# A change to a kernel

A Trainium2 kernel in raw Bass. Each change is traced through the code before it is run; then its result is given, and at the end why.

## The inputs

From the reference program:

~~~python
kernel_name = 'mk_cond_resid_d2_seqx_r2_b4e9fa'
~~~

The reference program's inputs, by name, type and shape:

~~~text
x: float32 [8, 512, 512]
cond_256: float32 [8, 128]
mask_SxS_bk1: bool [512, 512]
L0_cond_Wq: float32 [512, 512]
L0_cond_Wk: float32 [512, 512]
L0_cond_Wv: float32 [512, 512]
L0_cond_Wo: float32 [512, 512]
L0_cond_rms_scale: float32 [512]
L0_cond_Wc: float32 [1024, 128]
L0_cond_bc: float32 [1024]
L1_cond_q_right: float32 [4, 128]
L1_cond_spectral_gate: float32 [1, 1, 1, 128]
~~~

## The kernel

This version passes the check below. Parts that the changes do not touch are left out, as marked.

~~~python
from contextlib import ExitStack
import concourse.bass as bass
from concourse import mybir
ALU = mybir.AluOpType
ACT = mybir.ActivationFunctionType
AX_X = mybir.AxisListType.X
F32 = mybir.dt.float32
F32R = mybir.dt.float32r
BF16 = mybir.dt.bfloat16
U8 = mybir.dt.uint8
P = 128
B, S, E = 8, 512, 512
H, D = 16, 32
C = 128
KC = E // P
TC = S // P
HG = P // D
NG = H // HG
HALF = S // 2
STEPS = 2 * NG
TILES = 2 * HG
MASKED = 1e30
QSCALE = -float(D) ** -0.5
RMS_EPS, NORM_EPS = 1e-6, 1e-8
def f32(ap):
    return ap.bitcast(F32)
def projections(nc, xT, wT, scr, wo_hi, wo_lo):
    with ExitStack() as ctx:
        def sb(name, shape, dt):
            return ctx.enter_context(nc.sbuf_tensor(name, shape, dt))
        def sem(name):
            return ctx.enter_context(nc.semaphore(name))
# ... lines 33 to 41 left out
        proj = ctx.enter_context(nc.psum_tensor("proj", [P, 4, 512], F32))
        w_in = [sem(f"w_in{i}") for i in range(2)]
        x_in = [sem(f"x_in{i}") for i in range(2)]
# ... lines 45 to 51 left out
        VT, QKT = TC, 2 * NG
        TASKS = VT + QKT
        W_ORDER = (2, 0, 1, 3)
        block = ctx.enter_context(nc.Block())
        @block.sync
        def _(sp):
            def load_x(b, p):
                sp.dma_start(x_raw[:, p], xT[b].rearrange("(k p) t -> p k t", p=P)).then_inc(x_in[p], 16)
            def load_w(n):
                sp.dma_start(w_raw[:, n % 2], wT[W_ORDER[n]].rearrange("(k p) e -> p k e", p=P)).then_inc(w_in[n % 2], 16)
            load_w(0)
            load_x(0, 0)
            load_w(1)
            load_x(1, 1)
            for n in (2, 3):
                sp.wait_ge(w_lo_ready, n - 1)
                load_w(n)
            def store_v(b, c):
                sp.wait_ge(v_copied, VT * b + c + 1)
                sp.dma_start(scr["v"][b, c], v_out[:, c, :]).then_inc(v_stored[c], 16)
            def store_qk(b, which, g):
                j = g
                sp.wait_ge(qk_lo_ready, QKT * b + NG * which + g + 1)
                to = scr["qk"[which]][b * NG + g]
                sp.dma_start(to[0], f32(qk_hi[:, j, :])).then_inc(qk_stored[j], 16)
                sp.dma_start(to[1], f32(qk_lo[:, j, :])).then_inc(qk_stored[j], 16)
            def batch(b, p, more):
                for c in range(TC):
                    store_v(b, c)
                if more:
                    sp.wait_ge(x_lo_ready, b + 1)
                    load_x(b + 2, p)
                for which in range(2):
                    for g in range(NG):
                        store_qk(b, which, g)
            with sp.Fori(0, B - 3, 2) as b:
                batch(b, 0, True)
                batch(b + 1, 1, True)
            batch(B - 2, 0, False)
            batch(B - 1, 1, False)
            for j in range(4):
                sp.wait_ge(v_stored[j], 16 * B)
                sp.wait_ge(qk_stored[j], 16 * 4 * B)
        @block.scalar
        def _(act):
            def split_w(n):
                act.wait_ge(w_in[n % 2], 16 * (n // 2 + 1))
                act.activation(w_hi[W_ORDER[n]][:, :, :], w_raw[:, n % 2], ACT.Copy).then_inc(w_hi_ready, 1)
            def split_x(b, p):
                act.wait_ge(x_in[p], 8 * (b - p) + 16)
                if not (isinstance(b, int) and b < 2):
                    act.wait_ge(projected, TASKS * (b - 1))
                act.activation(x_hi[:, p], x_raw[:, p], ACT.Copy).then_inc(x_hi_ready, 1)
            def batch(b, p, more, first=False):
                for c in range(VT):
                    act.wait_ge(projected, TASKS * b + c + 1)
                    if not first:
                        act.wait_ge(v_stored[c], 16 * b)
                    act.activation(v_out[:, c, :], proj[:, c, :], ACT.Copy).then_inc(v_copied, 1)
                for m in range(QKT):
                    act.wait_ge(projected, TASKS * b + VT + m + 1)
                    if not (first and m < 4):
                        act.wait_ge(qk_stored[m % 4], 64 * b + 32 * (m // 4))
                    act.activation(qk_hi[:, m % 4, :], proj[:, m % 4, :], ACT.Copy,
                                   scale=QSCALE if m < NG else 1.0).then_inc(qk_hi_ready, 1)
                    if m == 1 and more:
                        split_x(b + 1, 1 - p)
            split_w(0)
            split_x(0, 0)
            for n in (1, 2, 3):
                split_w(n)
            batch(0, 0, True, first=True)
            with act.Fori(1, B - 2, 2) as b:
                batch(b, 1, True)
                batch(b + 1, 0, True)
            batch(B - 1, 1, False)
        @block.vector
        def _(dve):
            def split_w(n):
                dve.wait_ge(w_hi_ready, n + 1)
                dve.tensor_tensor(w_lo[W_ORDER[n]][:, :, :], w_raw[:, n % 2], f32(w_hi[W_ORDER[n]][:, :, :]),
                                  ALU.subtract).then_inc(w_lo_ready, 1)
            def split_x(b, p):
                dve.wait_ge(x_hi_ready, b + 1)
                dve.tensor_tensor(x_lo[:, p], x_raw[:, p], f32(x_hi[:, p]), ALU.subtract).then_inc(x_lo_ready, 1)
            def batch(b, p, more):
                for m in range(QKT):
                    dve.wait_ge(qk_hi_ready, QKT * b + m + 1)
                    dve.scalar_tensor_tensor(qk_lo[:, m % 4, :], proj[:, m % 4, :], QSCALE if m < NG else 1.0,
                                             f32(qk_hi[:, m % 4, :]), ALU.mult, ALU.subtract).then_inc(qk_lo_ready, 1)
                    if m == 1 and more:
                        split_x(b + 1, 1 - p)
            split_w(0)
            split_x(0, 0)
            for n in (1, 2, 3):
                split_w(n)
            with dve.Fori(0, B - 3, 2) as b:
                batch(b, 0, True)
                batch(b + 1, 1, True)
            batch(B - 2, 0, True)
            batch(B - 1, 1, False)
        @block.tensor
        def _(pe):
            def passes(out, hi, lo, other_hi, other_lo):
                for k in range(KC):
                    pe.matmul(out, hi(k), other_hi(k), start=(k == 0), stop=False)
                    pe.matmul(out, hi(k), other_lo(k), start=False, stop=False)
                    last = pe.matmul(out, lo(k), other_hi(k), start=False, stop=(k == KC - 1))
                last.then_inc(projected, 1)
            def batch(b, p, first=False):
                for c in range(VT):
                    if c == 0:
                        pe.wait_ge(x_lo_ready, b + 1)
                    if first:
                        pe.wait_ge(w_lo_ready, 1)
                    else:
                        pe.wait_ge(qk_lo_ready, QKT * b - 4 + c + 1)
                    t = slice(c * P, (c + 1) * P)
                    passes(proj[:, c, :], lambda k: x_hi[:, p, k, t], lambda k: x_lo[:, p, k, t],
                           lambda k: w_hi[2][:, k, :], lambda k: w_lo[2][:, k, :])
                for m in range(QKT):
                    if m < 4:
                        pe.wait_ge(v_copied, VT * b + m + 1)
                    else:
                        pe.wait_ge(qk_lo_ready, QKT * b + m - 3)
                    w = m // NG
                    if first and m % NG == 0:
                        pe.wait_ge(w_lo_ready, 2 + w)
                    e = slice((m % NG) * P, (m % NG + 1) * P)
                    passes(proj[:, m % 4, :], lambda k: w_hi[w][:, k, e], lambda k: w_lo[w][:, k, e],
                           lambda k: x_hi[:, p, k, :], lambda k: x_lo[:, p, k, :])
            batch(0, 0, first=True)
            with pe.Fori(1, B - 2, 2) as b:
                batch(b, 1)
                batch(b + 1, 0)
            batch(B - 1, 1)
def constants(nc, mask, condT, cond, wcT, bc, rms_scale, q_right, gate, mod_scr, mask_bias, rot, ident):
    with ExitStack() as ctx:
        def sb(name, shape, dt=F32):
            return ctx.enter_context(nc.sbuf_tensor(name, shape, dt))
        def sem(name):
            return ctx.enter_context(nc.semaphore(name))
# ... lines 194 to 210 left out
        mod = sb("mod", [B, 2 * E])
        mod2 = sb("mod2", [B, 2 * E])
        quat = sb("quat", [P, 12, C])
        square = sb("square", [P, 12, C])
# ... lines 215 to 223 left out
        mod_ps = ctx.enter_context(nc.psum_tensor("mod_ps", [P, 3, 512], F32))
# ... lines 225 to 231 left out
        inv_ready = sem("inv_ready")
        unit_ready = sem("unit_ready")
        mod_stored = sem("mod_stored")
        LOADS = 10
        block = ctx.enter_context(nc.Block())
        @block.sync
        def _(sp):
            def rows(ap, n):
                return ap.partition_broadcast(n)
            sp.dma_start(cT[:, :], condT).then_inc(loaded, 16)
            sp.dma_start(wc[:, :], wcT).then_inc(loaded, 16)
            sp.dma_start(mask_words[:, :, :], mask.rearrange("(c p) t -> p c t", p=P)).then_inc(loaded, 16)
            sp.dma_start(quat[:, 0:8, :], rows(cond, P)).then_inc(loaded, 16)
            sp.dma_start(quat[:, 8:12, :], rows(q_right, P)).then_inc(loaded, 16)
            sp.dma_start(gate_b[:, :], rows(gate, P)).then_inc(loaded, 16)
            sp.dma_start(bc8[:, :], rows(bc, B)).then_inc(loaded, 16)
            sp.dma_start(rms8[:, :], rows(rms_scale, B)).then_inc(loaded, 16)
            sp.wait_ge(mod_ready, 1)
            sp.dma_start(mod_scr, mod2[:, :]).then_inc(mod_stored, 16)
            sp.wait_ge(mod_stored, 16)
        @block.scalar
        def _(act):
            act.wait_ge(loaded, 16 * 8)
            act.activation(c_exp[:, :], cT[:, :], ACT.Exp, scale=-1.0).then_inc(act_step, 1)
        @block.tensor
        def _(pe):
            pe.wait_ge(silu_ready, 1)
            for h in range(2):
                pe.matmul(mod_ps[0:B, h, :], c_silu[:, :], wc[:, h * E:(h + 1) * E],
                          start=True, stop=True).then_inc(mod_matmul, 1)
            pe.wait_ge(nan_ready, 1)
            pe.matmul(mod_ps[0:B, 2, 0:1], ones8[:, :], nan_part[:, :], start=True, stop=True).then_inc(mod_matmul, 1)
# ... lines 264 to 344 left out
def attention(nc, x, scr, mod_scr, out, mask_bias, rot, ident, wo_hi, wo_lo):
    with ExitStack() as ctx:
        def sb(name, shape, dt=F32):
            return ctx.enter_context(nc.sbuf_tensor(name, shape, dt))
        def ps(name, shape):
            return ctx.enter_context(nc.psum_tensor(name, shape, F32))
        def sem(name):
            return ctx.enter_context(nc.semaphore(name))
        q_rows = sb("q_rows", [P, 2, HG, S], F32R)
        k_rows = sb("k_rows", [P, 2, HG, S], F32R)
        v_sb = sb("v_sb", [P, 2, TC, E], F32)
        probs = sb("probs", [P, 2, TILES, S])
        den = sb("den", [P, 2, TILES])
        least = sb("least", [P, 2, TILES])
        inv_den = sb("inv_den", [P, 2, HG, D])
        scale_T = sb("scale_T", [P, HALF])
        probs_T = sb("probs_T", [P, HG, TC, HALF])
        o_T = sb("o_T", [P, 2, HALF])
        o_hi = sb("o_hi", [P, 2, NG, S], F32R)
        o_lo = sb("o_lo", [P, 2, NG, S], F32R)
        mod = sb("mod_b", [P, 2, 2 * E])
        x_c = sb("x_c", [P, 2, E])
        x_s = sb("x_s", [P, 2, E])
        scaled = sb("scaled", [P, E])
        junk = sb("junk", [P, E])
# ... lines 370 to 372 left out
        neg_half = sb("neg_half2", [P, 1])
        mix = sb("mix", [P, 4, E])
        acc = sb("acc", [P, 2, E])
        score_ps = ps("score_ps", [P, 2, 512])
        prob_ps = ps("prob_ps", [P, 2, 512])
        value_ps = ps("value_ps", [P, 512])
        scale_ps = ps("scale_ps", [P, 512])
        y_ps = ps("y_ps", [P, 2, 512])
        q_in = [sem(f"q_in{i}") for i in range(2)]
        k_in = [sem(f"k_in{i}") for i in range(2)]
        v_in = [sem(f"v_in{i}") for i in range(2)]
        mod_in = [sem(f"mod_in{i}") for i in range(2)]
        x_in = [sem(f"xc_in{i}") for i in range(2)]
        stored = [sem(f"stored{i}") for i in range(2)]
        scores = sem("scores")
        masked = sem("masked")
        exped = sem("exped")
        inverted = sem("inverted")
        turned = sem("turned")
        out_act, out_dve = sem("out_act"), sem("out_dve")
        scale_turned = sem("scale_turned")
        scale_out = sem("scale_out")
        valued = sem("valued")
        o_scaled = sem("o_scaled")
# ... lines 397 to 400 left out
        scaled_ready = sem("scaled_ready")
        shifted = sem("shifted")
# ... lines 403 to 407 left out
        rotated = sem("rotated")
        BY_ACT = (0, 2, 4, 6, 7)
        BY_DVE = tuple(r for r in range(TILES) if r not in BY_ACT)
# ... lines 411 to 415 left out
        def take_waits(eng):
            eng.sem_inc(passed, 1)
        def known(v, least_value):
            return isinstance(v, int) and v < least_value
        block = ctx.enter_context(nc.Block())
        @block.sync
        def _(sp):
            def load_unit(u, g):
                p = g % 2
                if not known(u, 2):
                    sp.wait_ge(scores, TILES * 2 * (u - 1))
                for r in range(4):
                    rows = slice(r * D, (r + 1) * D)
                    sp.dma_start(f32(q_rows[rows, p]),
                                 scr["q"][u, r % 2].rearrange("(i d) t -> d i t", d=D)).then_inc(q_in[p], 16)
                    sp.dma_start(f32(k_rows[rows, p]),
                                 scr["k"][u, r // 2].rearrange("(i d) t -> d i t", d=D)).then_inc(k_in[p], 16)
            def load_v(b, p):
                if not known(b, 2):
                    sp.wait_ge(valued, STEPS * (b - 1))
                sp.dma_start(v_sb[:, p], scr["v"][b].rearrange("c p e -> p c e")).then_inc(v_in[p], 16)
            def load_mod(b, p):
                if not known(b, 2):
                    sp.wait_ge(summed, TC * (b - 1))
                sp.dma_start(mod[:, p], mod_scr[b].partition_broadcast(P)).then_inc(mod_in[p], 16)
            def load_x(b, c):
                if not (known(b, 1) and c < 2):
                    sp.wait_ge(shifted, TC * b + c - 1)
                sp.dma_start(x_c[:, c % 2], x[b, c * P:(c + 1) * P, :]).then_inc(x_in[c % 2], 16)
            def store(b, c):
                sp.wait_ge(rotated, TC * b + c + 1)
                sp.dma_start(out[b, c * P:(c + 1) * P, :], acc[:, c % 2]).then_inc(stored[c % 2], 16)
            def batch(b, p, first=False, last=False):
                for g in range(NG):
                    if not (last and g >= NG - 2):
                        load_unit(NG * b + g + 2, g)
                    if g == 0 and not last:
                        load_v(b + 1, 1 - p)
                    if g == 1:
                        load_mod(b, p)
                    if not first:
                        load_x(b - 1, g)
                        if g > 0:
                            store(b - 1, g - 1)
                if not first:
                    store(b - 1, TC - 1)
            load_unit(0, 0)
            load_v(0, 0)
            load_unit(1, 1)
            batch(0, 0, first=True)
            batch(1, 1)
            with sp.Fori(2, B - 3, 2) as b:
                batch(b, 0)
                batch(b + 1, 1)
            batch(B - 2, 0)
            batch(B - 1, 1, last=True)
            for c in range(TC):
                load_x(B - 1, c)
                store(B - 1, c)
            for j in range(2):
                sp.wait_ge(stored[j], 16 * TC * B // 2)
        @block.tensor
        def _(pe):
            def score(b, s, r):
# ... lines 480 to 482 left out
                    seen = 32 * (NG * b + g - p) + 64
                    pe.wait_ge(q_in[p], seen)
                    pe.wait_ge(k_in[p], seen)
                if not (known(n, 1) and r < 2):
                    pe.wait_ge(masked, TILES * n + r - 1)
                c = 2 * half + r % 2
                pe.matmul(score_ps[:, r % 2, :], q_rows[:, p, i, c * P:(c + 1) * P], k_rows[:, p, i, :],
                          start=True, stop=True).then_inc(scores, 1)
            def turn(n, s, r):
                if r % 2 == 0:
                    pe.wait_ge(exped, TILES * n + r + 2)
                if not (known(n, 1) and r < 2):
                    if r < 2:
                        moved_out(pe, n - 1, TILES - 2 + r)
                    else:
                        moved_out(pe, n, r - 2)
                for j in range(2):
                    for c in range(2):
                        key = (2 * (r % 2) + j) * P
                        last = pe.transpose(prob_ps[:, r % 2, j * HALF + c * P:j * HALF + (c + 1) * P],
                                            probs[:, s % 2, r // 2 * 2 + c, key:key + P], ident[:, :])
                last.then_inc(turned, 1)
            def value(n, g, p, bv):
                if g == 0 and bv is not None:
                    pe.wait_ge(v_in[p], 8 * (bv - p) + 16)
                pe.wait_ge(out_act, len(BY_ACT) * (n + 1))
                pe.wait_ge(out_dve, len(BY_DVE) * (n + 1))
                if not known(n, 1):
                    pe.wait_ge(o_scaled, n)
                for j in range(TC):
                    for i in range(HG):
                        h = HG * g + i
                        last = pe.matmul(value_ps[i * D:(i + 1) * D, 0:HALF], v_sb[:, p, j, h * D:(h + 1) * D],
                                         probs_T[:, i, j, :], start=(j == 0), stop=(j == TC - 1))
                last.then_inc(valued, 1)
            def turn_scale(n):
                pe.wait_ge(inverted, n + 1)
                if not known(n, 1):
                    pe.wait_ge(scale_out, n)
                for c in range(2):
                    last = pe.transpose(scale_ps[:, c * P:(c + 1) * P],
                                        inv_den[:, c].rearrange("p i d -> p (i d)"), ident[:, :])
                last.then_inc(scale_turned, 1)
            def project(b, p, c, k):
                if k == 0:
                    pe.wait_ge(o_ready, STEPS * b + STEPS - 1 + c // 2)
                    if not (known(b, 1) and c < 2):
                        pe.wait_ge(scaled_ready, TC * b + c - 1)
                t = slice(c * P, (c + 1) * P)
                y = y_ps[:, c % 2, :]
                pe.matmul(y, o_hi[:, p, k, t], wo_hi[:, k, :], start=(k == 0), stop=False)
                pe.matmul(y, o_hi[:, p, k, t], wo_lo[:, k, :], start=False, stop=False)
                last = pe.matmul(y, o_lo[:, p, k, t], wo_hi[:, k, :], start=False, stop=(k == KC - 1))
                if k == KC - 1:
                    last.then_inc(y_ready, 1)
            def batch(b, p, first=False, last=False):
                for s in range(STEPS):
                    n = STEPS * b + s
                    ahead = None if last and s == STEPS - 1 else (b, s + 1) if s < STEPS - 1 else (b + 1, 0)
                    for r in range(TILES):
                        if ahead:
                            score(*ahead, r)
                        if r % 2 == 0 and s % 2 == 1 and not first:
                            project(b - 1, 1 - p, s // 2, r // 2)
                        if r == 1 and not (first and s == 0):
                            if s:
                                value(n - 1, (s - 1) // 2, p, b if s == 1 else None)
                            else:
                                value(n - 1, NG - 1, 1 - p, None)
                        if r >= 1:
                            turn(n, s, r - 1)
                        if r == 5:
                            turn_scale(n)
                    turn(n, s, TILES - 1)
            for r in range(TILES):
# ... lines 558 to 562 left out
                batch(b + 1, 1)
            batch(B - 2, 0)
            batch(B - 1, 1, last=True)
            value(STEPS * B - 1, NG - 1, 1, None)
            for c in range(TC):
                for k in range(KC):
                    project(B - 1, 1, c, k)
        @block.vector
        def _(dve):
            def mask(n, s, r):
                dve.wait_ge(scores, TILES * n + r + 1)
                if not known(n, 2):
                    dve.wait_ge(turned, TILES * (n - 2) + r // 2 * 2 + 2)
                take_waits(dve)
                c = 2 * (s % 2) + r % 2
                dve.tensor_tensor_reduce(probs[:, s % 2, r, :], score_ps[:, r % 2, :], mask_bias[:, c, :], 1.0, 3e38,
                                         ALU.add, ALU.min, least[:, s % 2, r:r + 1]).then_inc(masked, 1)
            def invert(n, s):
                dve.wait_ge(exped, TILES * (n + 1))
                if not known(n, 1):
                    dve.wait_ge(scale_turned, n)
                dve.reciprocal(inv_den[:, :, :, :],
                               den[:, s % 2].rearrange("p (i c) -> p c i", c=2).unsqueeze(3).to_broadcast([P, 2, HG, D])
                               ).then_inc(inverted, 1)
            def move_out(n, r):
                dve.wait_ge(turned, TILES * n + r + 1)
                if not known(n, 1):
                    dve.wait_ge(valued, n)
                dve.tensor_copy(probs_T[:, r // 2, 2 * (r % 2):2 * (r % 2) + 2, :],
                                prob_ps[:, r % 2, :].rearrange("p (j t) -> p j t", j=2)).then_inc(out_dve, 1)
            def scale(n, s):
                dve.wait_ge(valued, n + 1)
                dve.wait_ge(scale_out, n + 1)
                if not known(n, 2):
                    dve.wait_ge(o_ready, n - 1)
                dve.tensor_tensor(o_T[:, s % 2], value_ps[:, 0:HALF], scale_T[:, :], ALU.mult).then_inc(o_scaled, 1)
            def rescale(b, p, c):
                m = TC * b + c
                if c == 0:
                    dve.wait_ge(mod_in[p], 8 * (b - p) + 16)
                dve.wait_ge(squared, m + 1)
                if not known(m, 1):
                    dve.wait_ge(summed, m)
                dve.tensor_tensor(scaled[:, :], y_ps[:, c % 2, :], mod[:, p, E:], ALU.mult).then_inc(scaled_ready, 1)
            def residual(b, c):
                m = TC * b + c
                dve.wait_ge(scaled_ready, m + 1)
                dve.wait_ge(rstd_ready, m + 1)
                dve.wait_ge(shifted, m + 1)
                dve.scalar_tensor_tensor(x_s[:, c % 2], scaled[:, :], rstd[:, c % 2:c % 2 + 1], x_s[:, c % 2],
                                         ALU.mult, ALU.add).then_inc(summed, 1)
            def batch(b, p, first=False, last=False):
                for s in range(STEPS):
                    n = STEPS * b + s
                    for r in range(TILES):
                        if not (last and s == STEPS - 1):
                            mask(n + 1, s + 1, r)
                        if r == 1:
                            invert(n, s)
                        if r == 3 and not (first and s == 0):
                            scale(n - 1, s - 1)
                        if r >= 1 and r - 1 in BY_DVE:
                            move_out(n, r - 1)
                        if not first and s > 0 and s % 2 == 0 and r == 2:
                            rescale(b - 1, 1 - p, s // 2 - 1)
                        if not first and s > 0 and s % 2 == 0 and r == 6:
                            residual(b - 1, s // 2 - 1)
                    if TILES - 1 in BY_DVE:
                        move_out(n, TILES - 1)
                if not first:
                    rescale(b - 1, 1 - p, TC - 1)
                    residual(b - 1, TC - 1)
            for r in range(TILES):
                mask(0, 0, r)
            batch(0, 0, first=True)
# ... lines 638 to 640 left out
                batch(b + 1, 1)
            batch(B - 2, 0)
            batch(B - 1, 1, last=True)
            scale(STEPS * B - 1, STEPS - 1)
            for c in range(TC):
                rescale(B - 1, 1, c)
                residual(B - 1, c)
        @block.scalar
        def _(act):
            def exp(n, s, r):
                act.wait_ge(masked, TILES * n + r + 1)
                if r == 0 and not known(n, 2):
                    act.wait_ge(inverted, n - 1)
                act.activation(probs[:, s % 2, r, :], probs[:, s % 2, r, :], ACT.Exp, bias=least[:, s % 2, r:r + 1],
                               scale=-1.0, accum_out=den[:, s % 2, r:r + 1]).then_inc(exped, 1)
            def move_out(n, r):
                act.wait_ge(turned, TILES * n + r + 1)
                if not known(n, 1):
                    act.wait_ge(valued, n)
                act.activation(probs_T[:, r // 2, 2 * (r % 2):2 * (r % 2) + 2, :],
                               prob_ps[:, r % 2, :].rearrange("p (j t) -> p j t", j=2), ACT.Copy).then_inc(out_act, 1)
            def scale_out_(n):
                act.wait_ge(scale_turned, n + 1)
                if not known(n, 1):
                    act.wait_ge(o_scaled, n)
                act.activation(scale_T[:, :], scale_ps[:, 0:HALF], ACT.Copy).then_inc(scale_out, 1)
            def square(b, c):
                m = TC * b + c
                act.wait_ge(y_ready, m + 1)
                if not known(m, 1):
                    act.wait_ge(squared, m)
                if not known(m, 2):
                    act.wait_ge(mean_ready, m - 1)
                act.activation(junk[:, :], y_ps[:, c % 2, :], ACT.Square,
                               accum_out=sum_sq[:, c % 2:c % 2 + 1]).then_inc(squared, 1)
            def batch(b, p, first=False, last=False):
                for s in range(STEPS):
                    n = STEPS * b + s
                    for r in range(TILES):
                        if not (last and s == STEPS - 1):
                            exp(n + 1, s + 1, r)
                        if r >= 1 and r - 1 in BY_ACT:
                            move_out(n, r - 1)
                        if r == 7:
                            scale_out_(n)
                        if not first and s > 0 and s % 2 == 0 and r == 0:
                            square(b - 1, s // 2 - 1)
                    if TILES - 1 in BY_ACT:
                        move_out(n, TILES - 1)
                if not first:
                    square(b - 1, TC - 1)
            for r in range(TILES):
                exp(0, 0, r)
            batch(0, 0, first=True)
            batch(1, 1)
            with act.Fori(2, B - 3, 2) as b:
                batch(b, 0)
                batch(b + 1, 1)
            batch(B - 2, 0)
            batch(B - 1, 1, last=True)
            for c in range(TC):
                square(B - 1, c)
        @block.gpsimd
        def _(pool):
            def split(b, p, s):
                n = STEPS * b + s
                g, half = s // 2, s % 2
                t = slice(half * HALF, (half + 1) * HALF)
                if s == 0 and not known(b, 2):
                    pool.wait_ge(y_ready, TC * (b - 1))
                pool.wait_ge(o_scaled, n + 1)
                take_waits(pool)
                pool.tensor_copy(o_hi[:, p, g, t], o_T[:, s % 2]).then_inc(o_hi_ready, 1)
                pool.wait_ge(o_hi_ready, n + 1)
                pool.tensor_tensor(o_lo[:, p, g, t], o_T[:, s % 2], f32(o_hi[:, p, g, t]),
                                   ALU.subtract).then_inc(o_ready, 1)
            def shift(b, p, c):
                m = TC * b + c
                if c == 0:
                    pool.wait_ge(mod_in[p], 8 * (b - p) + 16)
                pool.wait_ge(x_in[c % 2], 16 * (2 * b + c // 2 + 1))
                if not known(m, 2):
                    pool.wait_ge(rotated, m - 1)
                pool.tensor_tensor(x_s[:, c % 2], x_c[:, c % 2], mod[:, p, 0:E], ALU.add).then_inc(shifted, 1)
            def rms(b, c):
                m = TC * b + c
                pool.wait_ge(squared, m + 1)
                take_waits(pool)
                pool.tensor_scalar(mean_sq[:, c % 2:c % 2 + 1], sum_sq[:, c % 2:c % 2 + 1], 1.0 / E, RMS_EPS,
                                   ALU.mult, ALU.add).then_inc(mean_ready, 1)
                pool.wait_ge(mean_ready, m + 1)
                if not known(m, 2):
                    pool.wait_ge(summed, m - 1)
                pool.tensor_tensor(rstd[:, c % 2:c % 2 + 1], mean_sq[:, c % 2:c % 2 + 1], neg_half[:, :],
                                   ALU.pow).then_inc(rstd_ready, 1)
            def rotate(b, c):
                m = TC * b + c
                pool.wait_ge(summed, m + 1)
                if not known(m, 2):
                    pool.wait_ge(stored[c % 2], 16 * (2 * b + c // 2))
                if not known(m, 1):
                    pool.wait_ge(rotated, m)
                for j in range(4):
                    pool.tensor_tensor(mix[:, j, :].rearrange("p (i d) -> p i d", i=4), rot[:, j],
                                       x_s[:, c % 2, j * C:(j + 1) * C].unsqueeze(1).to_broadcast([P, 4, C]),
                                       ALU.mult).then_inc(mixing, 1)
                pool.wait_ge(mixing, 4 * m + 4)
                pool.tensor_tensor(mix[:, 0:2, :], mix[:, 0:2, :], mix[:, 2:4, :], ALU.add).then_inc(paired, 1)
                pool.wait_ge(paired, m + 1)
                pool.tensor_tensor(acc[:, c % 2], mix[:, 0, :], mix[:, 1, :], ALU.add).then_inc(rotated, 1)
            def batch(b, p, first=False):
                for s in range(STEPS):
                    if s == 0:
                        if not first:
                            split(b - 1, 1 - p, STEPS - 1)
                    else:
                        split(b, p, s - 1)
                    if not first:
                        c = s // 2
                        if s % 2 == 0:
                            shift(b - 1, 1 - p, c)
                            if c > 0:
                                rms(b - 1, c - 1)
                        elif c > 0:
                            rotate(b - 1, c - 1)
                if not first:
                    rms(b - 1, TC - 1)
                    rotate(b - 1, TC - 1)
            pool.memset(neg_half[:, :], -0.5).then_inc(half_set, 1)
            pool.wait_ge(half_set, 1)
            batch(0, 0, first=True)
# ... lines 772 to 774 left out
                batch(b + 1, 1)
            batch(B - 2, 0)
            batch(B - 1, 1)
            split(B - 1, 1, STEPS - 1)
            for c in range(TC):
                shift(B - 1, 1, c)
                rms(B - 1, c)
                rotate(B - 1, c)
def program(nc, x, xT, cond, condT, mask, wT, rms_scale, wcT, bc, q_right, gate, out):
    scr = {n: nc.dram_tensor(f"{n}_scratch", (B * NG, 2, P, S), F32, kind="Internal").ap() for n in "qk"}
    scr["v"] = nc.dram_tensor("v_scratch", (B, TC, P, E), F32, kind="Internal").ap()
    mod_scr = nc.dram_tensor("mod_scratch", (B, 2 * E), F32, kind="Internal").ap()
    with ExitStack() as ctx:
        wo_hi = ctx.enter_context(nc.sbuf_tensor("wo_hi", [P, KC, E], F32R))
        wo_lo = ctx.enter_context(nc.sbuf_tensor("wo_lo", [P, KC, E], F32R))
        mask_bias = ctx.enter_context(nc.sbuf_tensor("mask_bias", [P, TC, S], BF16))
        rot = ctx.enter_context(nc.sbuf_tensor("rot", [P, 4, 4, C], F32))
        ident = ctx.enter_context(nc.sbuf_tensor("ident", [P, P], F32))
# ... lines 793 to 795 left out
def kernel(**inputs):
# ... lines 797 to 819 left out
    dram = {n: nc.dram_tensor(f"in_{n}", a.shape, mybir.dt.from_np(a.dtype), kind="ExternalInput").ap()
            for n, a in arrays.items()}
    out = nc.dram_tensor("out_0", (B, S, E), F32, kind="ExternalOutput").ap()
# ... lines 823 to 828 left out
~~~

## The check

Each version is built for the chip and then run in the instruction-level simulator with its race detector on. The run must end, and the outputs must be finite and agree with the reference within bounds. A version can fail by a data race, a semaphore race, a deadlock, NaN or inf, wrong values, a read of memory that it has not written, or a refusal by the build. The simulator fills memory that was never written with NaN and refuses most reads of bytes that still belong to an earlier tile.

## Change 1, to the kernel above

~~~diff
--- before.py
+++ after.py
@@ -356,14 +356,14 @@
         probs = sb("probs", [P, 2, TILES, S])
         den = sb("den", [P, 2, TILES])
         least = sb("least", [P, 2, TILES])
+        inv_sum = sb("inv_sum", [P, 2, HG])
         inv_den = sb("inv_den", [P, 2, HG, D])
         scale_T = sb("scale_T", [P, HALF])
-        probs_T = sb("probs_T", [P, HG, TC, HALF])
+        probs_T = sb("probs_T", [P, 2, HG, TC, HALF])
         o_T = sb("o_T", [P, 2, HALF])
         o_hi = sb("o_hi", [P, 2, NG, S], F32R)
         o_lo = sb("o_lo", [P, 2, NG, S], F32R)
         mod = sb("mod_b", [P, 2, 2 * E])
-        x_c = sb("x_c", [P, 2, E])
         x_s = sb("x_s", [P, 2, E])
         scaled = sb("scaled", [P, E])
         junk = sb("junk", [P, E])
@@ -373,11 +373,11 @@
         neg_half = sb("neg_half2", [P, 1])
         mix = sb("mix", [P, 4, E])
         acc = sb("acc", [P, 2, E])
-        score_ps = ps("score_ps", [P, 2, 512])
+        score_ps = ps("score_ps", [P, 4, 512])
         prob_ps = ps("prob_ps", [P, 2, 512])
-        value_ps = ps("value_ps", [P, 512])
-        scale_ps = ps("scale_ps", [P, 512])
-        y_ps = ps("y_ps", [P, 2, 512])
+        out_ps = ps("out_ps", [P, 2, HALF])
+        value_ps, scale_ps = out_ps[:, 0, :], out_ps[:, 1, :]
+        y_ps = ps("y_ps", [P, 512])
         q_in = [sem(f"q_in{i}") for i in range(2)]
         k_in = [sem(f"k_in{i}") for i in range(2)]
         v_in = [sem(f"v_in{i}") for i in range(2)]
@@ -387,6 +387,7 @@
         scores = sem("scores")
         masked = sem("masked")
         exped = sem("exped")
+        inv_ready = sem("inv_ready2")
         inverted = sem("inverted")
         turned = sem("turned")
         out_act, out_dve = sem("out_act"), sem("out_dve")
@@ -417,6 +418,10 @@
             eng.sem_inc(passed, 1)
         def known(v, least_value):
             return isinstance(v, int) and v < least_value
+        def chunk_before(b, p, s):
+            if s % 2 or known(b, 1) or (s == 0 and known(b, 2)):
+                return None
+            return (b - 1, 1 - p, s // 2 - 1) if s else (b - 2, p, TC - 1)
         block = ctx.enter_context(nc.Block())
         @block.sync
         def _(sp):
@@ -440,25 +445,25 @@
                 sp.dma_start(mod[:, p], mod_scr[b].partition_broadcast(P)).then_inc(mod_in[p], 16)
             def load_x(b, c):
                 if not (known(b, 1) and c < 2):
-                    sp.wait_ge(shifted, TC * b + c - 1)
-                sp.dma_start(x_c[:, c % 2], x[b, c * P:(c + 1) * P, :]).then_inc(x_in[c % 2], 16)
+                    sp.wait_ge(rotated, TC * b + c - 1)
+                sp.dma_start(x_s[:, c % 2], x[b, c * P:(c + 1) * P, :]).then_inc(x_in[c % 2], 16)
             def store(b, c):
                 sp.wait_ge(rotated, TC * b + c + 1)
                 sp.dma_start(out[b, c * P:(c + 1) * P, :], acc[:, c % 2]).then_inc(stored[c % 2], 16)
             def batch(b, p, first=False, last=False):
                 for g in range(NG):
+                    if not first:
+                        load_x(b - 1, g)
                     if not (last and g >= NG - 2):
                         load_unit(NG * b + g + 2, g)
                     if g == 0 and not last:
                         load_v(b + 1, 1 - p)
                     if g == 1:
                         load_mod(b, p)
-                    if not first:
-                        load_x(b - 1, g)
-                        if g > 0:
-                            store(b - 1, g - 1)
-                if not first:
-                    store(b - 1, TC - 1)
+                    if g > 0 and not first:
+                        store(b - 1, g - 1)
+                    if g == 0 and not known(b, 2):
+                        store(b - 2, TC - 1)
             load_unit(0, 0)
             load_v(0, 0)
             load_unit(1, 1)
@@ -471,7 +476,11 @@
             batch(B - 1, 1, last=True)
             for c in range(TC):
                 load_x(B - 1, c)
-                store(B - 1, c)
+                if c == 0:
+                    store(B - 2, TC - 1)
+                else:
+                    store(B - 1, c - 1)
+            store(B - 1, TC - 1)
             for j in range(2):
                 sp.wait_ge(stored[j], 16 * TC * B // 2)
         @block.tensor
@@ -483,10 +492,10 @@
                     seen = 32 * (NG * b + g - p) + 64
                     pe.wait_ge(q_in[p], seen)
                     pe.wait_ge(k_in[p], seen)
-                if not (known(n, 1) and r < 2):
-                    pe.wait_ge(masked, TILES * n + r - 1)
+                if not (known(n, 1) and r < 4):
+                    pe.wait_ge(masked, TILES * n + r - 3)
                 c = 2 * half + r % 2
-                pe.matmul(score_ps[:, r % 2, :], q_rows[:, p, i, c * P:(c + 1) * P], k_rows[:, p, i, :],
+                pe.matmul(score_ps[:, r % 4, :], q_rows[:, p, i, c * P:(c + 1) * P], k_rows[:, p, i, :],
                           start=True, stop=True).then_inc(scores, 1)
             def turn(n, s, r):
                 if r % 2 == 0:
@@ -502,23 +511,26 @@
                         last = pe.transpose(prob_ps[:, r % 2, j * HALF + c * P:j * HALF + (c + 1) * P],
                                             probs[:, s % 2, r // 2 * 2 + c, key:key + P], ident[:, :])
                 last.then_inc(turned, 1)
-            def value(n, g, p, bv):
-                if g == 0 and bv is not None:
+            def value(n, s, p, bv):
+                g = s // 2
+                if bv is not None:
                     pe.wait_ge(v_in[p], 8 * (bv - p) + 16)
                 pe.wait_ge(out_act, len(BY_ACT) * (n + 1))
                 pe.wait_ge(out_dve, len(BY_DVE) * (n + 1))
+                pe.wait_ge(scale_out, n + 1)
                 if not known(n, 1):
                     pe.wait_ge(o_scaled, n)
                 for j in range(TC):
                     for i in range(HG):
                         h = HG * g + i
-                        last = pe.matmul(value_ps[i * D:(i + 1) * D, 0:HALF], v_sb[:, p, j, h * D:(h + 1) * D],
-                                         probs_T[:, i, j, :], start=(j == 0), stop=(j == TC - 1))
+                        last = pe.matmul(value_ps[i * D:(i + 1) * D, :], v_sb[:, p, j, h * D:(h + 1) * D],
+                                         probs_T[:, s % 2, i, j, :], start=(j == 0), stop=(j == TC - 1))
                 last.then_inc(valued, 1)
             def turn_scale(n):
                 pe.wait_ge(inverted, n + 1)
                 if not known(n, 1):
                     pe.wait_ge(scale_out, n)
+                    pe.wait_ge(o_scaled, n)
                 for c in range(2):
                     last = pe.transpose(scale_ps[:, c * P:(c + 1) * P],
                                         inv_den[:, c].rearrange("p i d -> p (i d)"), ident[:, :])
@@ -526,10 +538,10 @@
             def project(b, p, c, k):
                 if k == 0:
                     pe.wait_ge(o_ready, STEPS * b + STEPS - 1 + c // 2)
-                    if not (known(b, 1) and c < 2):
-                        pe.wait_ge(scaled_ready, TC * b + c - 1)
+                    if not (known(b, 1) and c == 0):
+                        pe.wait_ge(scaled_ready, TC * b + c)
                 t = slice(c * P, (c + 1) * P)
-                y = y_ps[:, c % 2, :]
+                y = y_ps[:, :]
                 pe.matmul(y, o_hi[:, p, k, t], wo_hi[:, k, :], start=(k == 0), stop=False)
                 pe.matmul(y, o_hi[:, p, k, t], wo_lo[:, k, :], start=False, stop=False)
                 last = pe.matmul(y, o_lo[:, p, k, t], wo_hi[:, k, :], start=False, stop=(k == KC - 1))
@@ -544,14 +556,13 @@
                             score(*ahead, r)
                         if r % 2 == 0 and s % 2 == 1 and not first:
                             project(b - 1, 1 - p, s // 2, r // 2)
-                        if r == 1 and not (first and s == 0):
-                            if s:
-                                value(n - 1, (s - 1) // 2, p, b if s == 1 else None)
-                            else:
-                                value(n - 1, NG - 1, 1 - p, None)
+                        if r == 2 and s > 0:
+                            value(n - 1, s - 1, p, b if s == 1 else None)
+                        if r == 2 and s == 0 and not first:
+                            value(n - 1, STEPS - 1, 1 - p, None)
                         if r >= 1:
                             turn(n, s, r - 1)
-                        if r == 5:
+                        if r == 6:
                             turn_scale(n)
                     turn(n, s, TILES - 1)
             for r in range(TILES):
@@ -563,7 +574,7 @@
                 batch(b + 1, 1)
             batch(B - 2, 0)
             batch(B - 1, 1, last=True)
-            value(STEPS * B - 1, NG - 1, 1, None)
+            value(STEPS * B - 1, STEPS - 1, 1, None)
             for c in range(TC):
                 for k in range(KC):
                     project(B - 1, 1, c, k)
@@ -575,27 +586,28 @@
                     dve.wait_ge(turned, TILES * (n - 2) + r // 2 * 2 + 2)
                 take_waits(dve)
                 c = 2 * (s % 2) + r % 2
-                dve.tensor_tensor_reduce(probs[:, s % 2, r, :], score_ps[:, r % 2, :], mask_bias[:, c, :], 1.0, 3e38,
+                dve.tensor_tensor_reduce(probs[:, s % 2, r, :], score_ps[:, r % 4, :], mask_bias[:, c, :], 1.0, 3e38,
                                          ALU.add, ALU.min, least[:, s % 2, r:r + 1]).then_inc(masked, 1)
             def invert(n, s):
                 dve.wait_ge(exped, TILES * (n + 1))
                 if not known(n, 1):
                     dve.wait_ge(scale_turned, n)
-                dve.reciprocal(inv_den[:, :, :, :],
-                               den[:, s % 2].rearrange("p (i c) -> p c i", c=2).unsqueeze(3).to_broadcast([P, 2, HG, D])
-                               ).then_inc(inverted, 1)
-            def move_out(n, r):
+                dve.reciprocal(inv_sum[:, :, :], den[:, s % 2].rearrange("p (i c) -> p c i", c=2)).then_inc(inv_ready, 1)
+                dve.wait_ge(inv_ready, n + 1)
+                dve.tensor_copy(inv_den[:, :, :, :], inv_sum[:, :, :].unsqueeze(3).to_broadcast([P, 2, HG, D])
+                                ).then_inc(inverted, 1)
+            def move_out(n, s, r):
                 dve.wait_ge(turned, TILES * n + r + 1)
-                if not known(n, 1):
-                    dve.wait_ge(valued, n)
-                dve.tensor_copy(probs_T[:, r // 2, 2 * (r % 2):2 * (r % 2) + 2, :],
+                if not known(n, 2):
+                    dve.wait_ge(valued, n - 1)
+                dve.tensor_copy(probs_T[:, s % 2, r // 2, 2 * (r % 2):2 * (r % 2) + 2, :],
                                 prob_ps[:, r % 2, :].rearrange("p (j t) -> p j t", j=2)).then_inc(out_dve, 1)
             def scale(n, s):
                 dve.wait_ge(valued, n + 1)
                 dve.wait_ge(scale_out, n + 1)
                 if not known(n, 2):
                     dve.wait_ge(o_ready, n - 1)
-                dve.tensor_tensor(o_T[:, s % 2], value_ps[:, 0:HALF], scale_T[:, :], ALU.mult).then_inc(o_scaled, 1)
+                dve.tensor_tensor(o_T[:, s % 2], value_ps, scale_T[:, :], ALU.mult).then_inc(o_scaled, 1)
             def rescale(b, p, c):
                 m = TC * b + c
                 if c == 0:
@@ -603,8 +615,8 @@
                 dve.wait_ge(squared, m + 1)
                 if not known(m, 1):
                     dve.wait_ge(summed, m)
-                dve.tensor_tensor(scaled[:, :], y_ps[:, c % 2, :], mod[:, p, E:], ALU.mult).then_inc(scaled_ready, 1)
-            def residual(b, c):
+                dve.tensor_tensor(scaled[:, :], y_ps[:, :], mod[:, p, E:], ALU.mult).then_inc(scaled_ready, 1)
+            def residual(b, p, c):
                 m = TC * b + c
                 dve.wait_ge(scaled_ready, m + 1)
                 dve.wait_ge(rstd_ready, m + 1)
@@ -619,19 +631,16 @@
                             mask(n + 1, s + 1, r)
                         if r == 1:
                             invert(n, s)
-                        if r == 3 and not (first and s == 0):
+                        if r == 4 and not (first and s == 0):
                             scale(n - 1, s - 1)
                         if r >= 1 and r - 1 in BY_DVE:
-                            move_out(n, r - 1)
-                        if not first and s > 0 and s % 2 == 0 and r == 2:
-                            rescale(b - 1, 1 - p, s // 2 - 1)
-                        if not first and s > 0 and s % 2 == 0 and r == 6:
-                            residual(b - 1, s // 2 - 1)
+                            move_out(n, s, r - 1)
+                        if r == 2 and chunk_before(b, p, s):
+                            rescale(*chunk_before(b, p, s))
+                        if r == 6 and chunk_before(b, p, s):
+                            residual(*chunk_before(b, p, s))
                     if TILES - 1 in BY_DVE:
-                        move_out(n, TILES - 1)
-                if not first:
-                    rescale(b - 1, 1 - p, TC - 1)
-                    residual(b - 1, TC - 1)
+                        move_out(n, s, TILES - 1)
             for r in range(TILES):
                 mask(0, 0, r)
             batch(0, 0, first=True)
@@ -641,10 +650,12 @@
                 batch(b + 1, 1)
             batch(B - 2, 0)
             batch(B - 1, 1, last=True)
+            rescale(B - 2, 0, TC - 1)
             scale(STEPS * B - 1, STEPS - 1)
+            residual(B - 2, 0, TC - 1)
             for c in range(TC):
                 rescale(B - 1, 1, c)
-                residual(B - 1, c)
+                residual(B - 1, 1, c)
         @block.scalar
         def _(act):
             def exp(n, s, r):
@@ -653,25 +664,25 @@
                     act.wait_ge(inverted, n - 1)
                 act.activation(probs[:, s % 2, r, :], probs[:, s % 2, r, :], ACT.Exp, bias=least[:, s % 2, r:r + 1],
                                scale=-1.0, accum_out=den[:, s % 2, r:r + 1]).then_inc(exped, 1)
-            def move_out(n, r):
+            def move_out(n, s, r):
                 act.wait_ge(turned, TILES * n + r + 1)
-                if not known(n, 1):
-                    act.wait_ge(valued, n)
-                act.activation(probs_T[:, r // 2, 2 * (r % 2):2 * (r % 2) + 2, :],
+                if not known(n, 2):
+                    act.wait_ge(valued, n - 1)
+                act.activation(probs_T[:, s % 2, r // 2, 2 * (r % 2):2 * (r % 2) + 2, :],
                                prob_ps[:, r % 2, :].rearrange("p (j t) -> p j t", j=2), ACT.Copy).then_inc(out_act, 1)
             def scale_out_(n):
                 act.wait_ge(scale_turned, n + 1)
                 if not known(n, 1):
                     act.wait_ge(o_scaled, n)
-                act.activation(scale_T[:, :], scale_ps[:, 0:HALF], ACT.Copy).then_inc(scale_out, 1)
-            def square(b, c):
+                act.activation(scale_T[:, :], scale_ps, ACT.Copy).then_inc(scale_out, 1)
+            def square(b, p, c):
                 m = TC * b + c
                 act.wait_ge(y_ready, m + 1)
                 if not known(m, 1):
                     act.wait_ge(squared, m)
                 if not known(m, 2):
                     act.wait_ge(mean_ready, m - 1)
-                act.activation(junk[:, :], y_ps[:, c % 2, :], ACT.Square,
+                act.activation(junk[:, :], y_ps[:, :], ACT.Square,
                                accum_out=sum_sq[:, c % 2:c % 2 + 1]).then_inc(squared, 1)
             def batch(b, p, first=False, last=False):
                 for s in range(STEPS):
@@ -680,15 +691,13 @@
                         if not (last and s == STEPS - 1):
                             exp(n + 1, s + 1, r)
                         if r >= 1 and r - 1 in BY_ACT:
-                            move_out(n, r - 1)
+                            move_out(n, s, r - 1)
                         if r == 7:
                             scale_out_(n)
-                        if not first and s > 0 and s % 2 == 0 and r == 0:
-                            square(b - 1, s // 2 - 1)
+                        if r == 0 and chunk_before(b, p, s):
+                            square(*chunk_before(b, p, s))
                     if TILES - 1 in BY_ACT:
-                        move_out(n, TILES - 1)
-                if not first:
-                    square(b - 1, TC - 1)
+                        move_out(n, s, TILES - 1)
             for r in range(TILES):
                 exp(0, 0, r)
             batch(0, 0, first=True)
@@ -698,8 +707,9 @@
                 batch(b + 1, 1)
             batch(B - 2, 0)
             batch(B - 1, 1, last=True)
+            square(B - 2, 0, TC - 1)
             for c in range(TC):
-                square(B - 1, c)
+                square(B - 1, 1, c)
         @block.gpsimd
         def _(pool):
             def split(b, p, s):
@@ -719,10 +729,8 @@
                 if c == 0:
                     pool.wait_ge(mod_in[p], 8 * (b - p) + 16)
                 pool.wait_ge(x_in[c % 2], 16 * (2 * b + c // 2 + 1))
-                if not known(m, 2):
-                    pool.wait_ge(rotated, m - 1)
-                pool.tensor_tensor(x_s[:, c % 2], x_c[:, c % 2], mod[:, p, 0:E], ALU.add).then_inc(shifted, 1)
-            def rms(b, c):
+                pool.tensor_tensor(x_s[:, c % 2], x_s[:, c % 2], mod[:, p, 0:E], ALU.add).then_inc(shifted, 1)
+            def rms(b, p, c):
                 m = TC * b + c
                 pool.wait_ge(squared, m + 1)
                 take_waits(pool)
@@ -733,7 +741,7 @@
                     pool.wait_ge(summed, m - 1)
                 pool.tensor_tensor(rstd[:, c % 2:c % 2 + 1], mean_sq[:, c % 2:c % 2 + 1], neg_half[:, :],
                                    ALU.pow).then_inc(rstd_ready, 1)
-            def rotate(b, c):
+            def rotate(b, p, c):
                 m = TC * b + c
                 pool.wait_ge(summed, m + 1)
                 if not known(m, 2):
@@ -750,22 +758,16 @@
                 pool.tensor_tensor(acc[:, c % 2], mix[:, 0, :], mix[:, 1, :], ALU.add).then_inc(rotated, 1)
             def batch(b, p, first=False):
                 for s in range(STEPS):
-                    if s == 0:
-                        if not first:
-                            split(b - 1, 1 - p, STEPS - 1)
-                    else:
+                    if chunk_before(b, p, s):
+                        rms(*chunk_before(b, p, s))
+                    if s > 0:
                         split(b, p, s - 1)
-                    if not first:
-                        c = s // 2
-                        if s % 2 == 0:
-                            shift(b - 1, 1 - p, c)
-                            if c > 0:
-                                rms(b - 1, c - 1)
-                        elif c > 0:
-                            rotate(b - 1, c - 1)
-                if not first:
-                    rms(b - 1, TC - 1)
-                    rotate(b - 1, TC - 1)
+                    elif not first:
+                        split(b - 1, 1 - p, STEPS - 1)
+                    if s % 2 == 0 and not first:
+                        shift(b - 1, 1 - p, s // 2)
+                    if s % 2 == 1 and chunk_before(b, p, s - 1):
+                        rotate(*chunk_before(b, p, s - 1))
             pool.memset(neg_half[:, :], -0.5).then_inc(half_set, 1)
             pool.wait_ge(half_set, 1)
             batch(0, 0, first=True)
@@ -775,11 +777,15 @@
                 batch(b + 1, 1)
             batch(B - 2, 0)
             batch(B - 1, 1)
+            rms(B - 2, 0, TC - 1)
             split(B - 1, 1, STEPS - 1)
+            shift(B - 1, 1, 0)
+            rotate(B - 2, 0, TC - 1)
             for c in range(TC):
-                shift(B - 1, 1, c)
-                rms(B - 1, c)
-                rotate(B - 1, c)
+                rms(B - 1, 1, c)
+                if c + 1 < TC:
+                    shift(B - 1, 1, c + 1)
+                rotate(B - 1, 1, c)
 def program(nc, x, xT, cond, condT, mask, wT, rms_scale, wcT, bc, q_right, gate, out):
     scr = {n: nc.dram_tensor(f"{n}_scratch", (B * NG, 2, P, S), F32, kind="Internal").ap() for n in "qk"}
     scr["v"] = nc.dram_tensor("v_scratch", (B, TC, P, E), F32, kind="Internal").ap()
~~~

### Trace

1. Hunks in order.
- Buffers: adds `inv_sum` [P,2,HG], doubles `probs_T`, drops `x_c`.
- PSUM: `score_ps` 2 to 4 banks; `value_ps` and `scale_ps` become halves of `out_ps`; `y_ps` 2 to 1.
- Semaphore `inv_ready`; helper `chunk_before`.
- sync: `load_x` writes `x_s` and waits on `rotated`; chunk 3 of a batch is stored one batch later; tail reordered.
- tensor: `score` uses `r % 4`; `value` picks `probs_T` by `s % 2`, waits on `scale_out`, moves to r 2; `turn_scale` waits on `o_scaled`, moves to r 6; `project` waits for the previous chunk.
- vector: `invert` split in two; `move_out` waits one step less; `scale` at r 4; `rescale` and `residual` by `chunk_before`.
- scalar: the same `move_out` change; `square` by `chunk_before`.
- gpsimd: `shift` in place; `rms`, `split`, `rotate` reordered; tail.

2. Space. PSUM: `score_ps` 4 banks, `prob_ps` 2, `out_ps` 2*256*4 = 2048 bytes = 1, `y_ps` 1: exactly 8. SBUF per partition in attention: q, k, v 48 KiB, `probs` 32, `probs_T` 32, `o_hi` and `o_lo` 32, `mod` 8, `mix` 8, `x_s` and `acc` 8, `scaled` and `junk` 4, `inv_den`, `scale_T` and `o_T` 4: 176 KiB = 180224, plus about 200 bytes of small tensors. The outer tensors add 8+8+4+8 KiB and 512 bytes = 29184. The sum is near 209600. The Trainium skill's SBUF page gives about 208 KiB = 212992 after the scratch. About 3.4 KB remain; the few left-out declarations at 370 to 372 appear to hold only [P, 2] statistics such as `rstd`.

3. Can two engines meet in the shared `out_ps` bank? `value(n)` waits `pe.wait_ge(scale_out, n + 1)`, so the scalar read of step n is over, and `o_scaled, n`, so the vector read of n-1 is over. `turn_scale(n)` waits `scale_out, n` and `o_scaled, n`, so the vector read of `value(n-1)` is over. Scalar reads after `scale_turned, n + 1`, when only that transpose has followed; vector `scale(n)` reads after `valued, n + 1` and `scale_out, n + 1`. With n = 5: value 4, scale 4, turn_scale 5, scale_out 5, value 5, one after another. The bank has one accessor at a time.

4. Do the start flags damage a partial sum in that bank? By the skill's PSUM page, first_mm clears bits, not data, over bank by quadrant. All four j of `value` are issued without a `turn_scale` between them, and each i owns one 32-partition quadrant. Finished data are only read. Nothing is overwritten.

5. `score_ps`: tile r uses bank `r % 4` and waits `masked, 8n + r - 3`, meaning tile r-4 has been read. For n = 3, r = 0: masked 21, so tile 20, which is step 2's r 4, bank 0. The exemption n = 0, r < 4 is four first uses. The mask reads `r % 4` too.

6. `y_ps` single bank: `project` for chunk m waits `scaled_ready, TC * b + c` = m, so `rescale(m-1)` has read it; that rescale waited `squared, m`, closing the scalar read. Only m = 0 is exempt. In batch b, chunk c is projected at s = 2c+1, and its predecessor is rescaled at s = 2c, r 2; for c = 0 the predecessor is (b-2, 3) at s = 0. Consistent.

7. `probs_T[:, s % 2]`: `move_out(n)` waits `valued, n - 1`, so `value(n-2)` has finished with that half. `value(n-1, STEPS - 1, ...)` at s = 0 reads half 1, and 8b-1 is odd. The totals on `out_act` and `out_dve` order the writes before the read. `moved_out` is left out; the move-out counts it would use keep their order.

8. `invert`: reciprocal writes `inv_sum`, `dve.wait_ge(inv_ready, n + 1)` covers the same-engine read. Can reciprocal n overwrite what copy n-1 still reads? It waits `scale_turned, n`, and `turn_scale(n-1)` waited `inverted, n`. The next `exp` on `den` waits `inverted`, which follows the reciprocal through the copy. Broadcast and shapes [P,2,4] to [P,2,4,32] agree.

9. In-place `x_s`. DMA for chunk m waits `rotated, m - 1`, so chunk m-2 has been rotated, and `rotated` follows `mixing`, the only last readers. `shift` waits `x_in` 16*(2b + c//2 + 1): chunk (1,2) gives 64, its slot's fourth load. `residual` waits `shifted, m + 1`, `rotate` waits `summed, m + 1`. The removed wait `rotated, m - 1` in `shift` is now reached through the DMA.

10. `mod`: `rescale(b-2, p, 3)` reads `mod[p]` in batch b, s 0. `load_mod(b, p)` waits `summed, TC * (b - 1)`, which includes that chunk. No overlap.

11. `chunk_before` trips: b = 0 gives None throughout; b = 1 gives None at s 0, then (0,0,0..2); b = 2 at s 0 gives (0,0,3), then (1,1,0..2). After b = 7 chunk (6,3) remains, and each engine's tail handles it. Every chunk occurs once.

12. Cycle in steady state? At step n the tensor queue has value(n-1) at r 2; it needs `scale_out, n` (scalar, r 7 of n-1) and step n-1's move-outs, all earlier. `turn_scale(n)` at r 6 needs `scale(n-1)`, vector r 4, which needs mask r 4, value r 2 and `o_ready, n - 1`. Split n-2 sits in Pool's preceding iteration, ahead of that iteration's `rotate`. Vector `rescale` at r 2 needs `square` at r 0, needing a projection completed in the preceding step. `residual` at r 6 needs `rms`, first in Pool's same iteration; earlier Pool work needs residuals of earlier steps only.

13. sync in batch b: load_x(b-1,0) needs rotated through (b-2,2), Pool s 7 of b-1. Store (b-2,3) needs Pool s 1; load_x(b-1,1) the same, before shift at s 2. Unit 4b+2 is first scored in step 8b+3, issued in g 0; 4b+3 in step 8b+5, g 1, before the s 3 store; 4b+4 in step 8b+7, after the s 3 store. `rotate(b-1,1)` needs store (b-2,3), already issued in g 0. No ring forms.

14. Tail. Vector: rescale(6,3), scale(63), residual(6,3). value(63) does not need the rescale; project(7,0) needs scaled_ready 28 from it and o_ready 63. Pool: rms(6,3), split 63, shift(7,0), rotate(6,3). load_x(7,0) needs rotated 27, available. store(6,3) needs 28; load_x(7,1) needs 28; shift(7,1) follows. shift(7,2) comes before rotate(7,1) and needs load_x(7,2), rotated 29, plus store(7,0), also 29. Closes for 3 in the same way.

15. Statistics: `rms(m)` overwrites `mean_sq[c%2]`; an earlier `rotate(m-2)` waited `summed, m - 1`, behind `rstd_ready`. `square` waits `mean_ready, m - 1`. `acc` waits `stored[c % 2]`, whose count 2b + c//2 ignores when the store is issued.

16. No fault remains. The riskiest access is the shared `out_ps` bank, closed by `pe.wait_ge(scale_out, n + 1)` in `value` and `pe.wait_ge(o_scaled, n)` in `turn_scale`; next is the DMA into `x_s`, closed by `sp.wait_ge(rotated, TC * b + c - 1)`. Residual doubt lies in the thin SBUF margin and the unseen lines. The forecast is a pass.

Verdict before the run: it passes the check (chance of passing: 88 in 100).

### Result

The version passed the check.

## Why change 1 passed

A near version failed with a data race:

~~~text
PsumBankConflict: PSUM bank conflict (core 0): PE WRITE(out_ps) and the earlier DVE READ(out_ps) both use PSUM bank 6, partitions 0-31, and nothing orders them: the earlier instruction is DVE instruction #162 and engine PE is only synchronized with DVE instructions through #156.
Prior Instruction I-7368 : DVE TensorTensor wait:S[scale_out]>=1 out=[dt.float32@o_T_set:[[512, 128], [1, 256]]] in=[dt.float32@out_ps_set:[[512, 128], [1, 256]], dt.float32@scale_T_set:[[256, 128], [1, 256]]] op=AluOpType.mult  update:S[o_scaled]++1
[cut]
~~~

From that version to this one:

~~~diff
--- before.py
+++ after.py
@@ -518,4 +518,5 @@
                 pe.wait_ge(out_act, len(BY_ACT) * (n + 1))
                 pe.wait_ge(out_dve, len(BY_DVE) * (n + 1))
+                pe.wait_ge(scale_out, n + 1)
                 if not known(n, 1):
                     pe.wait_ge(o_scaled, n)
@@ -530,4 +531,5 @@
                 if not known(n, 1):
                     pe.wait_ge(scale_out, n)
+                    pe.wait_ge(o_scaled, n)
                 for c in range(2):
                     last = pe.transpose(scale_ps[:, c * P:(c + 1) * P],
@@ -561,5 +563,5 @@
                         if r >= 1:
                             turn(n, s, r - 1)
-                        if r == 5:
+                        if r == 6:
                             turn_scale(n)
                     turn(n, s, TILES - 1)
@@ -630,5 +632,5 @@
                         if r == 1:
                             invert(n, s)
-                        if r == 5 and not (first and s == 0):
+                        if r == 4 and not (first and s == 0):
                             scale(n - 1, s - 1)
                         if r >= 1 and r - 1 in BY_DVE:
~~~

The place most likely to break is the merge of `value_ps` and `scale_ps` into `out_ps`, halves of one 2 KiB bank. Before the change they were two tensors in separate banks, so `turn_scale` needed no order against the vector read of `value_ps`. The rule, from the Trainium skill's PSUM page and matched by the message, is that two engines may not touch one bank and quadrant unordered, even at different columns.

In the near version `turn_scale(n)` waited for `inverted` and `scale_out`, not for `scale(n - 1)`. The message's reader, a TensorTensor with `S[scale_out]>=1`, is `scale(0)`. The PE instruction is cut off, but the code leaves only a transpose of `turn_scale(1)`: `turn_scale(0)` and `value(0)` come before `scale(0)`, and `value(1)` already waited `o_scaled, 1`.

Here `pe.wait_ge(o_scaled, n)` in `turn_scale` puts that write after the read. In `value`, `pe.wait_ge(scale_out, n + 1)` covers the scalar read of `scale_ps`, as the `out_act` wait already does, since the scalar engine issues its last move-out of the step after `scale_out_(n)`; no printed run isolates that line. `turn_scale` moved to `r == 6` and `scale` to `r == 4`, so the scale is queued earlier than the transposes that wait for it. Neither the waits without the moves nor the moves without the waits is run, so the pair does not show which of them would suffice. The pass says nothing of the chip.

The trace in hindsight. The forecast was right. Step 3 decided it: it orders `value(4)`, `scale(4)`, `turn_scale(5)`, `scale_out_(5)` and `value(5)` with the help of the two added waits, which the near version lacked.

One count is false. Step 12 says that `scale(n-1)` needs "`o_ready, n - 1`. Split n-2"; the code waits `o_ready, n - 1` in `scale(n)`, so `scale(n-1)` waits for `o_ready` at n - 2, given by split n-3. The true wait is looser, so the conclusion stands.

Step 2's reading of the left-out declarations was a guess, and step 7 met the left-out `moved_out`. The result settles both doubts for this build and simulation: the tensors fit, and no conflict was reported.

To carry over. When two PSUM tensors are merged into one bank, check every access to either half against the other engines' accesses to both halves, reads against reads included, and find a wait for each pair, since the old waits need not cover the other half's readers.
